# A change to a kernel

A Trainium2 kernel in raw Bass. Each change is traced through the code before it is run; then its result is given, and at the end why.

## The inputs

From the reference program:

~~~python
kernel_name = 'mk_seq_preln_d1_jaxref_r8_4cb5c0'
_drawn_inputs = setup_inputs
def setup_inputs(seed: int=0):
    np.random.seed(seed)
    _w = jnp.asarray
    def _L0_attn_setup():
        import jax, jax.numpy as jnp
        import numpy as np
        HEADS = 16
        DIM_HEAD = 64
        EPS = 1e-08
        key = jax.random.key(seed)
        ks = jax.random.split(key, 5)
        B, N, D = (2, 256, 128)
        inner = HEADS * DIM_HEAD
        return {'x': jax.random.normal(ks[0], (B, N, D), jnp.float32), 'Wq': jax.random.normal(ks[1], (D, inner), jnp.float32) * D ** (-0.5), 'Wkv': jax.random.normal(ks[2], (D, 2 * inner), jnp.float32) * D ** (-0.5), 'Wo': jax.random.normal(ks[3], (inner, D), jnp.float32) * inner ** (-0.5), 'bo': jax.random.normal(ks[4], (D,), jnp.float32) * 0.02}
    _L0_attn_in = _L0_attn_setup()
    def _L0_ffn_setup():
        import jax, jax.numpy as jnp
        import numpy as np
        E, H, I = (8, 128, 64)
        NG, TKG, TOPK = (4, 2, 4)
        SCALE = 2.5
        def _mlp(x, wg, wu, wd):
            return jax.nn.silu(x @ wg) * (x @ wu) @ wd
        key = jax.random.key(seed)
        ks = jax.random.split(key, 8)
        s = 0.02
        return {'hidden_states': jax.random.normal(ks[0], (32, 32, H), jnp.float32), 'gate_w': jax.random.normal(ks[1], (E, H), jnp.float32) * np.float32(np.sqrt(2.0 / H)), 'correction_bias': jnp.zeros((E,), jnp.float32), 'Wg': jax.random.normal(ks[2], (E, H, I), jnp.float32) * s, 'Wu': jax.random.normal(ks[3], (E, H, I), jnp.float32) * s, 'Wd': jax.random.normal(ks[4], (E, I, H), jnp.float32) * s, 'Wg_s': jax.random.normal(ks[5], (H, I), jnp.float32) * s, 'Wu_s': jax.random.normal(ks[6], (H, I), jnp.float32) * s, 'Wd_s': jax.random.normal(ks[7], (I, H), jnp.float32) * s}
    _L0_ffn_in = _L0_ffn_setup()
    _d = {'L0_attn_x': _L0_attn_in['x'], 'L0_attn_Wq': _L0_attn_in['Wq'], 'L0_attn_Wkv': _L0_attn_in['Wkv'], 'L0_attn_Wo': _L0_attn_in['Wo'], 'L0_attn_bo': _L0_attn_in['bo'], 'L0_ffn_gate_w': _L0_ffn_in['gate_w'], 'L0_ffn_correction_bias': _L0_ffn_in['correction_bias'], 'L0_ffn_Wg': _L0_ffn_in['Wg'], 'L0_ffn_Wu': _L0_ffn_in['Wu'], 'L0_ffn_Wd': _L0_ffn_in['Wd'], 'L0_ffn_Wg_s': _L0_ffn_in['Wg_s'], 'L0_ffn_Wu_s': _L0_ffn_in['Wu_s'], 'L0_ffn_Wd_s': _L0_ffn_in['Wd_s']}
    _x0 = _d['L0_attn_x']
    _d['L0_attn_x'] = jax.random.normal(jax.random.fold_in(jax.random.key(seed), 1), (4, 1024, 128), dtype=_x0.dtype)
    del _x0
    return _d
def setup_inputs(seed=0):
    import zlib
    import numpy as np
    out = dict(_drawn_inputs(seed))
    spreads = {'L0_ffn_correction_bias': (0.0, 0.8)}
    factors = {'L0_attn_bo': 2.799,
     'L0_ffn_gate_w': 8.0,
     'L0_ffn_Wg': 8.0,
     'L0_ffn_Wu': 8.0,
     'L0_ffn_Wd': 8.0,
     'L0_ffn_Wg_s': 8.0,
     'L0_ffn_Wu_s': 8.0,
     'L0_ffn_Wd_s': 8.0}
    for name, (base, spread) in spreads.items():
        noise = np.random.default_rng([zlib.crc32(name.encode()), seed]).standard_normal(out[name].shape)
        drawn = base * np.exp(spread * noise) if base else spread * noise
        out[name] = jnp.asarray(drawn.astype(out[name].dtype))
    for name, factor in factors.items():
        out[name] = (out[name] * factor).astype(out[name].dtype)
    return out
~~~

## The kernel

This version passes the check below. Parts that the changes do not touch are left out, as marked.

~~~python
from contextlib import ExitStack
import concourse.bass as bass
from concourse import mybir
from concourse.alu_op_type import AluOpType as ALU
F32 = mybir.dt.float32
F32R = mybir.dt.float32r
ACT = mybir.ActivationFunctionType
AX = mybir.AxisListType
P = 128
BANK = 512
LN_EPS = 1e-5
DEN_EPS = 1e-8
TOPK_EPS = 1e-20
ROUTED_SCALE = 2.5
TOPK, TOP_GROUPS = 4, 2
STEPS = 16
BLOCKS = STEPS // 2
P_SLOTS = 6
LAG_DOWN = 2
GROUPS = ((0, 7), (3, 4), (1, 6), (2, 5))
PLACES = ((0, 3), (1, 2), (0, 3), (1, 2))
UNITS = (("q", 0), ("q", 1), ("project", 0), ("k", 0), ("k", 1), ("v", 0), ("v", 1), ("project", 1))
LATER_X = {0: ((1, 0, False),), 1: ((1, 1, False),), 2: ((2, 0, False), (2, 1, True)), 3: ((3, 0, False),),
           7: ((3, 1, True),)}
PARTS = (("q", 0), ("q", 1), ("k", 0), ("k", 1))
MASKED = -3.0e38
def at_least(eng, sem, value):
    if isinstance(value, int) and value <= 0:
        return
    eng.wait_ge(sem, value)
def build(nc, x, Wq, Wkv, Wo, bo, gate_wT, bias, Wg, Wu, Wd, Wg_s, Wu_s, Wd_s, out):
    B, N, D = x.shape
    INNER = Wq.shape[1]
    DH = 64
    HP = INNER // P
    PAIRS = B * HP
    TB = N // P
    TILES = B * TB
    TT = TB // 2
    E, _, I = Wg.shape
    EI = E * I
    KD = EI // P
    NG = 4
    GS = E // NG
    QSCALE = float(DH) ** -0.5
    HALF = N // 2
    GT = HALF // P
# ... lines 48 to 50 left out
    SWAP_DMAS = 8
# ... lines 52 to 54 left out
    with ctx:
        def sb(name, shape, dt=F32):
            return ctx.enter_context(nc.sbuf_tensor(name, shape, dt))
        def pb(name, shape):
            return ctx.enter_context(nc.psum_tensor(name, shape, F32))
        def sem(name):
            return ctx.enter_context(nc.semaphore(name))
        ident = sb("ident", [P, P])
        later = sb("later", [P, P])
        earlier = sb("earlier", [P, E, E])
# ... lines 65 to 92 left out
        probsT = [sb(f"probsT{i}", [P, TB + 1, 2, P]) for i in range(3)]
# ... lines 94 to 124 left out
        s_ps = [pb(f"s_ps{i}", [P, N]) for i in range(2)]
        turned = pb("turned", [P, 2, BANK])
        t_ps = [turned[:, i, :] for i in range(2)]
        o_ps = pb("o_ps", [P, BANK])
        m_ps = pb("m_ps", [P, BANK])
# ... lines 130 to 144 left out
        normed_T = sem("normed_T")
        xT_ready = sem("xT_ready")
        rest_w_loaded = sem("rest_w_loaded")
        filled = sem("filled")
        high_ready = sem("high_ready")
        low_ready = sem("low_ready")
        wide_ready = sem("wide_ready")
        swapped = sem("swapped")
        v_filled = sem("v_filled")
        v_taken = sem("v_taken")
        s_ready = sem("s_ready")
        row_read = sem("row_read")
        max_ready = sem("max_ready")
        exp_done = sem("exp_done")
        den_summed = sem("den_summed")
        rden_ready = sem("rden_ready")
        scaled = sem("scaled")
        t_ready = sem("t_ready")
        t_taken = sem("t_taken")
        pv_done = sem("pv_done")
        o_taken = sem("o_taken")
        projected = sem("projected")
        added = sem("added")
        f_normed = sem("f_normed")
        f_T = sem("f_T")
        f_T_taken = sem("f_T_taken")
        f_T_low = sem("f_T_low")
        w_wide_loaded = sem("w_wide_loaded")
        w_high_ready = sem("w_high_ready")
        w_low_ready = sem("w_low_ready")
        f_logits = sem("f_logits")
        f_scores = sem("f_scores")
        g_link = sem("g_link")
        f_rtotal = sem("f_rtotal")
        f_weight = sem("f_weight")
        f_gates = sem("f_gates")
        f_up = sem("f_up")
# ... lines 182 to 191 left out
        block = ctx.enter_context(nc.Block())
        CONST_LOADS = 8
        FIRST_W, REST_W = 3, 3
        def half(c):
            return slice(c * HALF, (c + 1) * HALF)
        def tile_cols(t):
            return slice(t * P, (t + 1) * P)
        def all_groups(eng, group):
            groups = TILES // GT
            group(-1, 1, False, False, True)
            group(0, 0, True, False, True)
            group(1, 1, True, True, True)
            with eng.Fori(0, (groups - 4) // 2) as i:
                group(i * 2 + 2, 0, True, True, True)
                group(i * 2 + 3, 1, True, True, True)
            group(groups - 2, 0, True, True, True)
            group(groups - 1, 1, True, True, False)
            group(groups, 0, False, True, False)
        def before(g, j, cur, prev):
            if j >= LAG_DOWN:
                return (g, j - LAG_DOWN) if cur else None
            return (g - 1, j - LAG_DOWN + GT) if prev else None
        def tile_of(block, k):
            return GROUPS[block // 2 % 4][1 - k]
        def products(g):
            short, long = GROUPS[g]
            rest = [(j, 1, False, False) for j in range(short + 1, long + 1)]
            if short == 0:
                return [(0, 0, True, True), (0, 1, True, False)] + rest[:-1] + [(long, 1, False, True)]
            return [(0, None, True, False)] + rest + [(j, None, False, j == short) for j in range(1, short + 1)]
        def middle(g):
            columns = [2 if tile is None else 1 for _, tile, _, _ in products(g)]
            return min(k for k in range(len(columns)) if 2 * sum(columns[:k]) >= sum(columns))
        @block.sync
        def _(sp):
            def load_w(first, end, done):
                cols = slice(first, end)
                sp.dma_start(wqk[:, 0, cols], Wq[:, cols]).then_inc(done, 16)
                sp.dma_start(wqk[:, 1, cols], Wkv[:, cols]).then_inc(done, 16)
                sp.dma_start(wv[:, cols], Wkv[:, INNER:2 * INNER][:, cols]).then_inc(done, 16)
            for b in range(B):
                sp.dma_start(stream[:, b * TB:(b + 1) * TB, :],
                             x_t[:, b * TB:(b + 1) * TB, :]).then_inc(x_loaded[b], 16)
# ... lines 235 to 245 left out
            def swap(into, part, rows, cols, others):
                sp.dma_start(into[rows:rows + DH, 0:cols.stop - cols.start].bitcast(F32),
                             part[others:others + DH, cols].bitcast(F32)).then_inc(swapped, 16)
            for m in range(PAIRS):
                i = m % 2
                sp.wait_ge(low_ready, m * 4 + 2)
                for into, part in ((q_high_swap[i], q_high[i]), (q_low_swap[i], q_low[i])):
                    swap(into, part, 0, slice(0, N), DH)
                    swap(into, part, DH, slice(0, N), 0)
                sp.wait_ge(low_ready, m * 4 + 3)
                for into, part in ((k_high_swap[i], k_high[i]), (k_low_swap[i], k_low[i])):
                    swap(into, part, 0, half(0), DH)
                sp.wait_ge(low_ready, m * 4 + 4)
                for into, part in ((k_high_swap[i], k_high[i]), (k_low_swap[i], k_low[i])):
                    swap(into, part, DH, half(1), 0)
            sp.wait_ge(filled, PAIRS * 4)
            for c, w in ((0, Wg), (1, Wu)):
                sp.dma_start(w_wide[:, c * EI:(c + 1) * EI].rearrange("h (e i) -> h e i", e=E),
                             w.rearrange("e h i -> h e i")).then_inc(w_wide_loaded, 16)
        @block.gpsimd
        def _(pool):
# ... lines 267 to 277 left out
            def add_bo(b):
                pool.wait_ge(normed_ready, 2 * b + 2)
                nc.gpsimd.tensor_tensor(
                    stream[:, b * TB:(b + 1) * TB, :], stream[:, b * TB:(b + 1) * TB, :],
                    bo_all[:].unsqueeze(1).to_broadcast([P, TB, D]), ALU.add).then_inc(bo_added, 1)
            pool.wait_ge(w_loaded, CONST_LOADS * 16)
            add_bo(0)
            def scale(block, k):
                s = 2 * block + k
                t, pr = tile_of(block, k), probs[s % P_SLOTS]
                pool.wait_ge(rden_ready, block + 1)
                nc.gpsimd.tensor_scalar(pr[:, 0:(t + 1) * P], pr[:, 0:(t + 1) * P],
                                        rden[:, s % STEPS:s % STEPS + 1], 1.0,
                                        ALU.mult, ALU.mult).then_inc(scaled, 1)
            def split(m, what, c):
                i = PARTS.index((what, c))
                high, rest = (q_high, q_low) if what == "q" else (k_high, k_low)
                pool.wait_ge(wide_ready, (m - 1) * 4 + i + 1)
                nc.gpsimd.tensor_scalar(high[m % 2][:, half(c)], wide[i % 2][:], 1.0, 1.0,
                                        ALU.mult, ALU.mult).then_inc(high_ready, 1)
                pool.wait_ge(high_ready, m * 4 + i + 1)
                nc.gpsimd.tensor_tensor(rest[m % 2][:, half(c)], wide[i % 2][:],
                                        high[m % 2][:, half(c)].bitcast(F32), ALU.subtract).then_inc(low_ready, 1)
# ... lines 301 to 308 left out
            def weigh(g, par, j):
                n = g * GT + j
                pool.wait_ge(f_sig, n + 1)
                if j == 0:
                    pool.wait_ge(f_weight, g + 1)
                sg = sig[j % 2][:, 0:EI].rearrange("p (e i) -> p e i", e=E)
                nc.gpsimd.tensor_tensor(sg, sg, weight[par][:, j, :].unsqueeze(2).to_broadcast([P, E, I]),
                                        ALU.mult).then_inc(f_sigw, 1)
            def low_T(g, par):
                pool.wait_ge(f_T_taken, g + 1)
                nc.gpsimd.tensor_tensor(ffn_T_low[par], ffn_T[par], ffn_T_high[par].bitcast(F32),
                                        ALU.subtract).then_inc(f_T_low, 1)
            def group(g, par, cur, prev, nxt):
                if not cur and nxt:
                    low_T(g + 1, 1 - par)
                for j in range(GT):
                    if cur:
                        weigh(g, par, j)
                    if cur and nxt and j == 1:
                        low_T(g + 1, 1 - par)
            all_groups(pool, group)
        @block.scalar
        def _(sc):
            def take_xT(b, c, bank):
                sc.wait_ge(normed_T, b * 2 + c + 1)
                nc.scalar.copy(xT[:, b * N + c * HALF:b * N + (c + 1) * HALF], bank).then_inc(xT_ready, 1)
            def take_high(m, what, c, bank):
                sc.wait_ge(filled, m * 4 + PARTS.index((what, c)) + 1)
                high = (q_high if what == "q" else k_high)[m % 2]
                nc.scalar.activation(high[:, half(c)], bank, ACT.Copy,
                                     scale=QSCALE if what == "q" else 1.0).then_inc(high_ready, 1)
            def take_v(m, c, bank):
                sc.wait_ge(v_filled, m * 2 + c + 1)
                nc.scalar.copy(v[m % 2][:, c * 4:(c + 1) * 4, :],
                               bank.rearrange("p (t d) -> p t d", t=4)).then_inc(v_taken, 1)
            sc.wait_ge(var_ready, 1)
            nc.scalar.activation(std[:, 0:TB], var[:, 0:TB], ACT.Sqrt).then_inc(std_ready, 1)
            for c in range(2):
                take_xT(0, c, t_ps[c])
            sc.wait_ge(var_ready, 2)
            nc.scalar.activation(std[:, TB:TILES], var[:, TB:TILES], ACT.Sqrt).then_inc(std_ready, 1)
            for what, c in PARTS:
                take_high(0, what, c, first_bank[what, c])
            for c in range(2):
                take_v(0, c, first_bank["v", c])
            def exps(block, k):
                s, t = 2 * block + k, tile_of(block, k)
                at_least(sc, t_ready, s - P_SLOTS + 1)
                sc.wait_ge(max_ready, s + 1)
                nc.scalar.activation(probs[s % P_SLOTS][:, 0:(t + 1) * P], s_ps[k][:, 0:(t + 1) * P],
                                     ACT.Exp, bias=neg_max[:, s % STEPS:s % STEPS + 1],
                                     accum_out=exp_sum[:, s % STEPS:s % STEPS + 1]).then_inc(exp_done, 1)
            def take_T(block, k):
                group, t = block // 2, tile_of(block, k)
                row = GROUPS[group % 4][0] + 1 if k == 0 else 0
                at_least(sc, pv_done, group - 2)
                sc.wait_ge(t_ready, 2 * block + k + 1)
                nc.scalar.copy(
                    probsT[group % 3][:, row:row + t + 1, block % 2, :].rearrange("p j (r q) -> p r j q", r=2),
                    turned[:, :, 0:(t + 1) * DH].rearrange("p r (j q) -> p r j q", q=DH)).then_inc(t_taken, 1)
            def take_wide(m, what, c):
                i = PARTS.index((what, c))
                sc.wait_ge(filled, m * 4 + i + 1)
                at_least(sc, low_ready, m * 4 + i - 1)
                nc.scalar.activation(wide[i % 2][:], m_ps[:], ACT.Copy,
                                     scale=QSCALE if what == "q" else 1.0).then_inc(wide_ready, 1)
            def take_heads(n, c):
                sc.wait_ge(pv_done, n * 4 + 2 * (c + 1))
                at_least(sc, projected, (n - 1) * 2 + c + 1)
                nc.scalar.copy(heads[:, half(c)], o_ps[:]).then_inc(o_taken, 1)
            def take_unit(n, e):
                what, c = UNITS[e]
                if what in "qk" and n + 1 < PAIRS:
                    take_wide(n + 1, what, c)
                if what == "v" and n + 1 < PAIRS:
                    take_v(n + 1, c, m_ps[:])
                if n == 0:
                    for b, c, units_bank in LATER_X.get(e, ()):
                        take_xT(b, c, m_ps[:] if units_bank else o_ps[:])
            for n in range(PAIRS):
                for e in range(BLOCKS):
                    block = n * BLOCKS + e
                    if block > 0:
                        exps(block - 1, 1)
                        take_unit(*divmod(block - 1, BLOCKS))
                    if n > 0 and e % 4 == 0:
                        take_heads(n - 1, e // 4)
                    if block >= 2:
                        take_T(block - 2, 0)
                    exps(block, 0)
                    if block >= 2:
                        take_T(block - 2, 1)
                    if n == PAIRS - 1 and e == 4:
                        sc.wait_ge(w_wide_loaded, 2 * 16)
                        nc.scalar.copy(w_high[:], w_wide).then_inc(w_high_ready, 1)
            end = PAIRS * BLOCKS
            exps(end - 1, 1)
            take_heads(PAIRS - 1, 0)
            for block in (end - 2, end - 1):
                for k in range(2):
                    take_T(block, k)
            take_heads(PAIRS - 1, 1)
            sc.wait_ge(var_ready, 3)
            nc.scalar.activation(std[:, 0:TILES - TB], var[:, 0:TILES - TB],
                                 ACT.Sqrt).then_inc(std_ready, 1)
            def route_copy(g, par):
                sc.wait_ge(f_T, g + 1)
                at_least(sc, f_up, (g - 1) * GT)
                nc.scalar.copy(ffn_T[par], t_ps[0][:])
                nc.scalar.copy(ffn_T_high[par], t_ps[0][:]).then_inc(f_T_taken, 1)
            def route_score(g, par):
                at_least(sc, f_weight, g - 1)
                nc.scalar.activation(scores[par][:].rearrange("p t e -> p (t e)"),
                                     logits_ps, ACT.Sigmoid).then_inc(f_scores, 1)
            def expert(g, j):
                n, k = g * GT + j, j % 2
                sc.wait_ge(f_gates, n + 1)
                at_least(sc, f_silu, n - 1)
                nc.scalar.activation(sig[k][:, 0:EI], s_ps[k][:, 0:EI], ACT.Sigmoid).then_inc(f_sig, 1)
            def expert_shared(g, j):
                n, k = g * GT + j, j % 2
                nc.scalar.activation(sig[k][:, EI:EI + I], sh_ps[k][:, 0:I],
                                     ACT.Sigmoid).then_inc(f_sig_shared, 1)
            def expert_T(g, j):
                n, k = g * GT + j, j % 2
                at_least(sc, f_down, n - 1)
                sc.wait_ge(f_actT, n + 1)
                nc.scalar.copy(actT[k][:, 0:EI], t_ps[0][:])
                nc.scalar.copy(actT[k][0:I, EI:EI + P], sh_ps[k][0:I, 2 * I:2 * I + P])\
                    .then_inc(f_actT_taken, 1)
            def group(g, par, cur, prev, nxt):
                if not cur and nxt:
                    route_copy(g + 1, 1 - par)
                    sc.wait_ge(var_ready, 4)
                    nc.scalar.activation(std[:, TILES - TB:TILES], var[:, TILES - TB:TILES],
                                         ACT.Sqrt).then_inc(std_ready, 1)
                    sc.wait_ge(f_logits, 1)
                    route_score(g + 1, 1 - par)
                for j in range(GT):
# ... lines 448 to 452 left out
                    if cur:
                        sc.wait_ge(f_up, g * GT + j + 1)
                    if cur and nxt and j == 1:
                        route_score(g + 1, 1 - par)
# ... lines 457 to 462 left out
            def store(g, par):
                sc.wait_ge(f_result, g * GT + GT)
                sc.dma_start(out_t[:, bass.ds(g * GT, GT), :],
                             result[par].rearrange("p (t d) -> p t d", d=D)).then_inc(stored[par], 16)
            all_groups(sc, group)
            for done in stored:
                sc.wait_ge(done, TILES // GT // 2 * 16)
        @block.vector
        def _(dve):
            links = [0]
            def link(ins):
                links[0] += 1
                ins.then_inc(stat_link, 1)
                dve.wait_ge(stat_link, links[0])
            def spread(first, end):
                some = slice(first, end)
                me, mo = stats[:, some, 1], stats[:, some, 4]
                nc.vector.tensor_tensor(mean2[:, some], me, mo, ALU.add)
                nc.vector.tensor_tensor(diff[:, some], me, mo, ALU.subtract)
                link(nc.vector.tensor_tensor(m2[:, some], stats[:, some, 2], stats[:, some, 5], ALU.add))
                nc.vector.tensor_scalar(mean[:, some], mean2[:, some], 0.5, None, ALU.mult)
                link(nc.vector.scalar_tensor_tensor(var[:, some], diff[:, some], 0.25, diff[:, some],
                                                    ALU.mult, ALU.mult))
                link(nc.vector.scalar_tensor_tensor(var[:, some], m2[:, some], 1.0 / D, var[:, some],
                                                    ALU.mult, ALU.add))
                nc.vector.tensor_scalar(var[:, some], var[:, some], LN_EPS, None, ALU.add)\
                    .then_inc(var_ready, 1)
            def statistics(tiles):
                for t in tiles:
                    last = nc.vector.bn_stats(stats[:, t, :], stream[:, t, :])
                return last
            def normalise(b, c):
                at_least(dve, normed_T, 2 * b + c - 1)
                for t in range(4 * c, 4 * c + 4):
                    tile = b * TB + t
                    last = nc.vector.tensor_scalar(normed[:, t, :], stream[:, tile, :],
                                                   mean[:, tile:tile + 1], rstd[:, tile:tile + 1],
                                                   ALU.subtract, ALU.mult)
                last.then_inc(normed_ready, 1)
            def low(m, what, c, bank):
                dve.wait_ge(high_ready, m * 4 + PARTS.index((what, c)) + 1)
                high, rest = (q_high, q_low) if what == "q" else (k_high, k_low)
                nc.vector.scalar_tensor_tensor(
                    rest[m % 2][:, half(c)], bank, QSCALE if what == "q" else 1.0,
                    high[m % 2][:, half(c)].bitcast(F32), ALU.mult, ALU.subtract).then_inc(low_ready, 1)
            dve.wait_ge(x_loaded[0], 16)
            link(statistics(range(TB)))
# ... lines 510 to 514 left out
            for b in range(1, B):
                dve.wait_ge(x_loaded[b], 16)
                last = statistics(range(b * TB, (b + 1) * TB))
            link(last)
            spread(TB, TILES)
            dve.wait_ge(std_ready, 2)
            link(nc.vector.reciprocal(rstd[:, TB:TILES], std[:, TB:TILES]))
            for what, c in PARTS:
                low(0, what, c, first_bank[what, c])
            dve.wait_ge(consts_done, 1)
            def row_max(block, k):
                s = 2 * block + k
                dve.wait_ge(s_ready, s + 1)
                nc.vector.tensor_reduce(neg_max[:, s % STEPS:s % STEPS + 1], s_ps[k][:], AX.X, ALU.max, negate=True)\
                    .then_inc(row_read, 1)
            def mask(block, k):
                dve.wait_ge(row_read, 2 * block + k + 1)
                diagonal = s_ps[k][:, tile_cols(tile_of(block, k))]
                nc.vector.tensor_tensor(diagonal, diagonal, later[:], ALU.add).then_inc(max_ready, 1)
            def denominators(block):
                e = block % BLOCKS
                dve.wait_ge(exp_done, 2 * block + 2)
                nc.vector.tensor_scalar(den[:, 2 * e:2 * e + 2], exp_sum[:, 2 * e:2 * e + 2], DEN_EPS, None,
                                        ALU.add).then_inc(den_summed, 1)
            def invert(block):
                e = block % BLOCKS
                dve.wait_ge(den_summed, block + 1)
                nc.vector.reciprocal(rden[:, 2 * e:2 * e + 2], den[:, 2 * e:2 * e + 2]).then_inc(rden_ready, 1)
            def add(n, c):
                b = n // HP
                dve.wait_ge(projected, n * 2 + c + 1)
                dve.wait_ge(bo_added, b + 1)
                twos = slice(0, 4, 3) if c == 0 else slice(1, 3)
                dst = stream[:].rearrange("p (u t) d -> p u t d", t=4)[:, 2 * b:2 * b + 2, twos, :]
                nc.vector.tensor_tensor(dst, m_ps[:].rearrange("p (u t d) -> p u t d", u=2, t=2), dst,
                                        ALU.add).then_inc(added, 1)
            def norm_group(g, par):
                at_least(dve, f_T, g - 1)
                for j in range(GT):
                    tile = g * GT + j
                    if isinstance(tile, int):
                        src = stream[:, tile, :]
                        mu, rs = mean[:, tile:tile + 1], rstd[:, tile:tile + 1]
                    else:
                        src = stream[:, bass.ds(tile, 1), :].rearrange("p a d -> p (a d)")
                        mu, rs = mean[:, bass.ds(tile, 1)], rstd[:, bass.ds(tile, 1)]
                    last = nc.vector.tensor_scalar(ffn_in[par][:, j, :], src, mu, rs,
                                                   ALU.subtract, ALU.mult)
                last.then_inc(f_normed, 1)
            for n in range(PAIRS):
                for e in range(BLOCKS):
                    block = n * BLOCKS + e
                    if n == 0:
                        for b, c, _ in LATER_X.get(e, ()):
                            normalise(b, c)
                    if n == PAIRS - 1 and e < 6:
                        statistics(range(4 * e, 4 * e + 4))
                    row_max(block, 0)
                    if block > 0:
                        denominators(block - 1)
                    mask(block, 0)
                    if block > 0:
                        invert(block - 1)
                    row_max(block, 1)
                    mask(block, 1)
                    if UNITS[e][0] == "project" and n > 0:
                        add(n - 1, UNITS[e][1])
                    if n == PAIRS - 1 and e == 6:
                        dve.wait_ge(w_high_ready, 1)
                        nc.vector.tensor_tensor(w_low[:], w_wide, w_high[:].bitcast(F32),
                                                ALU.subtract).then_inc(w_low_ready, 1)
            denominators(PAIRS * BLOCKS - 1)
            invert(PAIRS * BLOCKS - 1)
            spread(0, TILES - TB)
            dve.wait_ge(std_ready, 3)
            link(nc.vector.reciprocal(rstd[:, 0:TILES - TB], std[:, 0:TILES - TB]))
            norm_group(0, 0)
            norm_group(1, 1)
            add(PAIRS - 1, 0)
            add(PAIRS - 1, 1)
            dve.wait_ge(added, 2 * PAIRS)
            link(statistics(range(TILES - TB, TILES)))
            spread(TILES - TB, TILES)
            dve.wait_ge(std_ready, 4)
            link(nc.vector.reciprocal(rstd[:, TILES - TB:TILES], std[:, TILES - TB:TILES]))
            def then(g, step, ins):
                ins.then_inc(g_link, 1)
                dve.wait_ge(g_link, g * ROUTE_LINKS + step)
            def compare(g, step, values, n, tie, above, lower):
                other = values.unsqueeze(2).to_broadcast([P, GT, n, n])
                own = values.unsqueeze(3).to_broadcast([P, GT, n, n])
                nc.vector.tensor_tensor(above[:], other, own, ALU.is_gt)
                then(g, step, nc.vector.tensor_tensor(tie[:], other, own, ALU.is_equal))
                then(g, step + 1, nc.vector.tensor_tensor(
                    tie[:], tie[:], lower.unsqueeze(1).to_broadcast([P, GT, n, n]), ALU.mult))
            def rank(g, step, tie, above, rank_):
                then(g, step, nc.vector.tensor_tensor(above[:], above[:], tie[:], ALU.add))
                then(g, step + 1, nc.vector.tensor_reduce(rank_[:], above[:], AX.X, ALU.add))
            ROUTE_LINKS = 15
            by_group = biased[:].rearrange("p t (g s) -> p t g s", s=GS)
            def route_groups(g, par):
                dve.wait_ge(f_scores, g + 1)
                then(g, 1, nc.vector.tensor_tensor(
                    biased[:], scores[par][:], bias_all[:].unsqueeze(1).to_broadcast([P, GT, E]), ALU.add))
                then(g, 2, nc.vector.tensor_tensor(group_score[:], by_group[:, :, :, 0],
                                                   by_group[:, :, :, 1], ALU.add))
                compare(g, 3, group_score[:], NG, tie_g, above_g, earlier[:, 0:NG, 0:NG])
                rank(g, 5, tie_g, above_g, rank_g)
            def route_experts(g, par):
                then(g, 7, nc.vector.tensor_scalar(keep_g[:], rank_g[:], float(TOP_GROUPS), None,
                                                   ALU.is_lt))
                then(g, 8, nc.vector.tensor_tensor(
                    choice[:].rearrange("p t (g s) -> p t g s", s=GS), by_group,
                    keep_g[:].unsqueeze(3).to_broadcast([P, GT, NG, GS]), ALU.mult))
                compare(g, 9, choice[:], E, tie_e, above_e, earlier[:])
            def route_ranks(g, par):
                rank(g, 11, tie_e, above_e, rank_e)
            def route_weights(g, par):
                then(g, 13, nc.vector.scalar_tensor_tensor(picked[:], rank_e[:], float(TOPK),
                                                           scores[par][:], ALU.is_lt, ALU.mult))
                then(g, 14, nc.vector.tensor_reduce(total[:], picked[:], AX.X, ALU.add))
                then(g, 15, nc.vector.tensor_scalar(total[:], total[:], TOPK_EPS, None, ALU.add))
                nc.vector.reciprocal(rtotal[:], total[:]).then_inc(f_rtotal, 1)
                dve.wait_ge(f_rtotal, g + 1)
                at_least(dve, f_sigw, (g - 1) * GT)
                nc.vector.scalar_tensor_tensor(weight[par][:], picked[:], ROUTED_SCALE,
                                               rtotal[:].unsqueeze(2).to_broadcast([P, GT, E]),
                                               ALU.mult, ALU.mult).then_inc(f_weight, 1)
            def activate(g, j):
                n, k = g * GT + j, j % 2
                dve.wait_ge(f_sigw, n + 1)
                at_least(dve, f_actT, n - 1)
                nc.vector.tensor_tensor(act[k][:, 0:EI], s_ps[k][:, 0:EI], sig[k][:, 0:EI], ALU.mult)
                dve.wait_ge(f_sig_shared, n + 1)
                nc.vector.tensor_tensor(act[k][:, EI:EI + I], sh_ps[k][:, 0:I],
                                        sig[k][:, EI:EI + I], ALU.mult).then_inc(f_silu, 1)
                dve.wait_ge(f_silu, n + 1)
                nc.vector.tensor_tensor(act[k][:, 0:EI], s_ps[k][:, EI:2 * EI], act[k][:, 0:EI], ALU.mult)
                nc.vector.tensor_tensor(act[k][:, EI:EI + I], sh_ps[k][:, I:2 * I],
                                        act[k][:, EI:EI + I], ALU.mult).then_inc(f_act, 1)
            def finish(g, par, j):
                n = g * GT + j
                dve.wait_ge(f_down, n + 1)
                if j == 0:
                    at_least(dve, stored[par], (g >> 1) * 16)
                if isinstance(n, int):
                    src = stream[:, n, :]
                else:
                    src = stream[:, bass.ds(n, 1), :].rearrange("p a d -> p (a d)")
                nc.vector.tensor_tensor(result[par][:, tile_cols(j)], t_ps[1][:, 0:P], src, ALU.add)\
                    .then_inc(f_result, 1)
            def group(g, par, cur, prev, nxt):
                if not cur and nxt:
                    route_groups(g + 1, 1 - par)
# ... lines 669 to 688 left out
        def _(pe):
            pe.wait_ge(consts_done, 1)
            def transpose_x(b, c, bank):
                pe.wait_ge(normed_ready, 2 * b + c + 1)
                for j in range(4):
                    last = nc.tensor.transpose(bank[:, tile_cols(j)], normed[:, 4 * c + j, :], ident[:])
                last.then_inc(normed_T, 1)
            def fill_first(what, c):
                w = wqk[:, "qk".index(what), 0:P]
                nc.tensor.matmul(first_bank[what, c], w, xT[:, half(c)], start=True, stop=True)\
                    .then_inc(filled, 1)
            def fill(m, what, c):
                w, first = wqk[:, "qk".index(what), :], m // HP * N + c * HALF
                for a in range(2):
                    rows, cols = slice(a * DH, (a + 1) * DH), slice(m % HP * P + a * DH, m % HP * P + (a + 1) * DH)
                    last = nc.tensor.matmul(m_ps[rows, :], w[:, cols], xT[:, first:first + HALF],
                                            start=True, stop=True)
                last.then_inc(filled, 1)
            def in_columns(bank, four, by):
                for j in range(4):
                    for a in range(2):
                        rows = slice(a * DH, (a + 1) * DH)
                        last = nc.tensor.matmul(bank[rows, tile_cols(j)], four[:, j * P + a * DH:j * P + (a + 1) * DH],
                                                by, start=True, stop=True)
                return last
            def fill_v_first(c, bank):
                for j in range(4):
                    last = nc.tensor.matmul(bank[:, tile_cols(j)], xT[:, tile_cols(4 * c + j)],
                                            wv[:, 0:P], start=True, stop=True)
                last.then_inc(v_filled, 1)
            def fill_v(m, c):
                first = m // HP * N + c * HALF
                in_columns(m_ps, xT[:, first:first + HALF], wv[:, tile_cols(m % HP)]).then_inc(v_filled, 1)
            def project(n, c):
                pe.wait_ge(o_taken, n * 2 + c + 1)
                in_columns(m_ps, heads[:, half(c)], wo[:, n % HP, :]).then_inc(projected, 1)
            def scores_of(block, slot):
                n, s, t, h = block // BLOCKS, 2 * block + slot, tile_of(block, slot), block % 2
                i = n % 2
                if block % BLOCKS == 0 and slot == 0:
                    pe.wait_ge(swapped, (n + 1) * SWAP_DMAS * 16)
                at_least(pe, exp_done, s - 1)
                three = ((q_high, q_high_swap, k_high, k_high_swap), (q_low, q_low_swap, k_high, k_high_swap),
                         (q_high, q_high_swap, k_low, k_low_swap))
                for k, (queries, q_swap, keys, k_swap) in enumerate(three):
                    for c in range(2):
                        rows = slice(c * DH, (c + 1) * DH)
                        qs = (queries if c == h else q_swap)[i][rows, tile_cols(t)]
                        ks = keys[i][rows, half(c)] if c == h else k_swap[i][rows, :]
                        last = nc.tensor.matmul(s_ps[slot][:, half(c)], qs, ks, start=(k == 0), stop=(k == 2))
                last.then_inc(s_ready, 1)
            def transposes(block, k):
                slot = (2 * block + k) % P_SLOTS
                pe.wait_ge(scaled, 2 * block + k + 1)
                at_least(pe, t_taken, 2 * block + k)
                for j in range(tile_of(block, k) + 1):
                    for r in range(2):
                        rows = slice(r * DH, (r + 1) * DH)
                        last = nc.tensor.transpose(turned[:, r, j * DH:(j + 1) * DH],
                                                   probs[slot][rows, tile_cols(j)], ident[rows, rows])
                last.then_inc(t_ready, 1)
            def values(group, second):
                n, g = divmod(group, 4)
                (short, _), (a, b) = GROUPS[g], PLACES[g]
                every, some = products(g), (slice(middle(g), None) if second else slice(0, middle(g)))
                buf = probsT[group % 3]
                if not second:
                    pe.wait_ge(t_taken, 4 * group + 4)
                    pe.wait_ge(v_taken, n * 2 + 2)
                    if g % 2 == 0:
                        at_least(pe, o_taken, n * 2 + g // 2)
                    if group == 0:
                        pe.wait_ge(xT_ready, 7)
                for j, tile, start, stop in every[some]:
                    if tile is None:
                        rows, places = slice(j, j + short + 2, short + 1), slice(a, b + 1, b - a)
                    elif tile == 0:
                        rows, places = slice(j, j + 1), slice(a, a + 1)
                    else:
                        rows, places = slice(short + 1 + j, short + 2 + j), slice(b, b + 1)
                    for h in range(2):
                        last = nc.tensor.matmul(
                            o_ps[h * DH:(h + 1) * DH, :].rearrange("p (t q) -> p t q", q=P)[:, places, :],
                            v[n % 2][:, j, h * DH:(h + 1) * DH], buf[:, rows, h, :], start=start, stop=stop)
                if second:
                    last.then_inc(pv_done, 1)
            def unit(n, e):
                what, c = UNITS[e]
                fills = n + 1 < PAIRS
                if (what, c) == ("q", 0) and fills:
                    if n > 1:
# ... lines 780 to 784 left out
                if (what, c) == ("k", 0) and fills:
                    if n > 0:
                        pe.wait_ge(added, 2 * n - 1)
                    else:
                        pe.wait_ge(xT_ready, 6)
                if what in "qk" and fills:
                    fill(n + 1, what, c)
                if what == "v" and fills:
                    if c == 0:
                        pe.wait_ge(wide_ready, n * 4 + 4)
                    else:
                        pe.wait_ge(v_taken, n * 2 + 3)
                    fill_v(n + 1, c)
                if what == "project" and n > 0:
                    if fills and c == 0:
                        pe.wait_ge(wide_ready, n * 4 + 2)
                    elif fills:
                        pe.wait_ge(v_taken, n * 2 + 4)
                    else:
                        pe.wait_ge(added, 2 * n - 2 + c)
                    project(n - 1, c)
# ... lines 806 to 838 left out
            for block in (end, end + 1):
                for k in range(2):
                    transposes(block - 2, k)
                values((block - 4) // 2, block % 2 == 1)
            pe.wait_ge(added, 2 * PAIRS - 2)
            project(PAIRS - 1, 0)
            values(PAIRS * 4 - 1, False)
            values(PAIRS * 4 - 1, True)
            pe.wait_ge(added, 2 * PAIRS - 1)
            project(PAIRS - 1, 1)
            def route_T(g, par):
                pe.wait_ge(f_normed, g + 1)
                at_least(pe, f_actT_taken, (g - 1) * GT - 1)
                for j in range(GT):
                    last = nc.tensor.transpose(t_ps[0][:, tile_cols(j)], ffn_in[par][:, j, :], ident[:])
                last.then_inc(f_T, 1)
            def route_logits(g, par):
                pe.wait_ge(f_T_taken, g + 1)
                for j in range(GT):
                    last = nc.tensor.matmul(logits_ps[:, j * E:(j + 1) * E], ffn_T[par][:, tile_cols(j)],
                                            wgate[:], start=True, stop=True)
                return last
            def wide(g, par, j, c):
                k, cols = j % 2, slice(c * EI, (c + 1) * EI)
                high, rest = ffn_T_high[par][:, tile_cols(j)], ffn_T_low[par][:, tile_cols(j)]
                nc.tensor.matmul(s_ps[k][:, cols], high, w_high[:, cols], start=True, stop=False)
                nc.tensor.matmul(s_ps[k][:, cols], high, w_low[:, cols], start=False, stop=False)
                return nc.tensor.matmul(s_ps[k][:, cols], rest, w_high[:, cols], start=False, stop=True)
            def gates(g, par, j):
                n = g * GT + j
                if j == 0:
                    pe.wait_ge(f_T_low, g + 1)
                at_least(pe, f_silu, n - 1)
                wide(g, par, j, 0).then_inc(f_gates, 1)
            def ups(g, par, j, route):
                n, k = g * GT + j, j % 2
                at_least(pe, f_act, n - 1)
                wide(g, par, j, 1)
                at_least(pe, f_actT_taken, n - 1)
                if route:
                    route_logits(g + 1, 1 - par)
                nc.tensor.matmul(sh_ps[k][:, 0:2 * I], ffn_T[par][:, tile_cols(j)], wshared[:],
                                 start=True, stop=True).then_inc(f_up, 1)
            def act_T(g, j, routed):
                n, k = g * GT + j, j % 2
                pe.wait_ge(f_act, n + 1)
                at_least(pe, f_actT_taken, n)
                at_least(pe, f_T_taken, routed)
                for b in range(KD):
                    nc.tensor.transpose(t_ps[0][:, tile_cols(b)], act[k][:, tile_cols(b)], ident[:])
                nc.tensor.transpose(sh_ps[k][0:I, 2 * I:2 * I + P], act[k][:, EI:EI + I], ident[:])\
                    .then_inc(f_actT, 1)
            def down(g, j):
                n, k = g * GT + j, j % 2
                pe.wait_ge(f_actT_taken, n + 1)
                at_least(pe, f_result, n)
                for b in range(KD):
                    nc.tensor.matmul(t_ps[1][:, 0:P], actT[k][:, tile_cols(b)], wd[:, b, :],
                                     start=(b == 0), stop=False)
                nc.tensor.matmul(t_ps[1][:, 0:P], actT[k][0:I, EI:EI + P], wd[0:I, KD, :],
                                 start=False, stop=True).then_inc(f_down, 1)
            def group(g, par, cur, prev, nxt):
                if not cur and nxt:
                    route_T(g + 1, 1 - par)
                    pe.wait_ge(added, 2 * PAIRS)
                    route_logits(g + 1, 1 - par).then_inc(f_logits, 1)
                    pe.wait_ge(f_scores, 1)
# ... lines 906 to 919 left out
_INS = ["L0_attn_x", "L0_attn_Wq", "L0_attn_Wkv", "L0_attn_Wo", "L0_attn_bo", "L0_ffn_gate_w",
        "L0_ffn_correction_bias", "L0_ffn_Wg", "L0_ffn_Wu", "L0_ffn_Wd", "L0_ffn_Wg_s",
        "L0_ffn_Wu_s", "L0_ffn_Wd_s"]
def kernel(**inputs):
# ... lines 924 to 928 left out
    for name in _INS:
# ... lines 930 to 934 left out
        args.append(nc.dram_tensor(f"in_{name}", a.shape, mybir.dt.from_np(a.dtype),
                                   kind="ExternalInput").ap())
    out = nc.dram_tensor("out", inputs["L0_attn_x"].shape, F32, kind="ExternalOutput").ap()
# ... lines 938 to 941 left out
~~~

## The check

Each version is built for the chip and then run in the instruction-level simulator with its race detector on. The run must end, and the outputs must be finite and agree with the reference within bounds. A version can fail by a data race, a semaphore race, a deadlock, NaN or inf, wrong values, a read of memory that it has not written, or a refusal by the build. The simulator fills memory that was never written with NaN and refuses most reads of bytes that still belong to an earlier tile. The race detector takes semaphore waits and drains, with what follows from them, as order. Queue order serves between TensorE's matmuls and transposes, except in the row-tile case below; on another engine it does not order a compute instruction's write after an earlier compute instruction's read, whatever the distance. It also counts as data races, when nothing orders them, two engines on one PSUM bank and 32-partition quadrant, reads included; two matmuls from different row tiles of one tiling mode into one bank and quadrant; and two Pool instructions in which different Q7 cores both read or both write the same 16 partitions, the cores being counted from each operand's start partition. A wait on an engine's compute instruction covers its earlier compute instructions. Most reads of SBUF or PSUM bytes last written under another tensor's name are refused, padding included.

## Change 1, to the kernel above

~~~diff
--- before.py
+++ after.py
@@ -160,7 +160,8 @@
         rden_ready = sem("rden_ready")
         scaled = sem("scaled")
         t_ready = sem("t_ready")
-        t_taken = sem("t_taken")
+        long_taken = sem("long_taken")
+        short_taken = sem("short_taken")
         pv_done = sem("pv_done")
         o_taken = sem("o_taken")
         projected = sem("projected")
@@ -358,14 +359,14 @@
                 nc.scalar.activation(probs[s % P_SLOTS][:, 0:(t + 1) * P], s_ps[k][:, 0:(t + 1) * P],
                                      ACT.Exp, bias=neg_max[:, s % STEPS:s % STEPS + 1],
                                      accum_out=exp_sum[:, s % STEPS:s % STEPS + 1]).then_inc(exp_done, 1)
-            def take_T(block, k):
-                group, t = block // 2, tile_of(block, k)
-                row = GROUPS[group % 4][0] + 1 if k == 0 else 0
+            def take_long(block):
+                group, (short, long) = block // 2, GROUPS[block // 2 % 4]
                 at_least(sc, pv_done, group - 2)
-                sc.wait_ge(t_ready, 2 * block + k + 1)
+                sc.wait_ge(t_ready, 2 * block + 1)
                 nc.scalar.copy(
-                    probsT[group % 3][:, row:row + t + 1, block % 2, :].rearrange("p j (r q) -> p r j q", r=2),
-                    turned[:, :, 0:(t + 1) * DH].rearrange("p r (j q) -> p r j q", q=DH)).then_inc(t_taken, 1)
+                    probsT[group % 3][:, short + 1:short + long + 2, block % 2, :]
+                    .rearrange("p j (r q) -> p r j q", r=2),
+                    turned[:, :, 0:(long + 1) * DH].rearrange("p r (j q) -> p r j q", q=DH)).then_inc(long_taken, 1)
             def take_wide(m, what, c):
                 i = PARTS.index((what, c))
                 sc.wait_ge(filled, m * 4 + i + 1)
@@ -388,25 +389,20 @@
             for n in range(PAIRS):
                 for e in range(BLOCKS):
                     block = n * BLOCKS + e
-                    if block > 0:
-                        exps(block - 1, 1)
-                        take_unit(*divmod(block - 1, BLOCKS))
                     if n > 0 and e % 4 == 0:
                         take_heads(n - 1, e // 4)
                     if block >= 2:
-                        take_T(block - 2, 0)
+                        take_long(block - 2)
                     exps(block, 0)
-                    if block >= 2:
-                        take_T(block - 2, 1)
+                    take_unit(n, e)
+                    exps(block, 1)
                     if n == PAIRS - 1 and e == 4:
                         sc.wait_ge(w_wide_loaded, 2 * 16)
                         nc.scalar.copy(w_high[:], w_wide).then_inc(w_high_ready, 1)
             end = PAIRS * BLOCKS
-            exps(end - 1, 1)
             take_heads(PAIRS - 1, 0)
             for block in (end - 2, end - 1):
-                for k in range(2):
-                    take_T(block, k)
+                take_long(block)
             take_heads(PAIRS - 1, 1)
             sc.wait_ge(var_ready, 3)
             nc.scalar.activation(std[:, 0:TILES - TB], var[:, 0:TILES - TB],
@@ -531,6 +527,14 @@
                 dve.wait_ge(row_read, 2 * block + k + 1)
                 diagonal = s_ps[k][:, tile_cols(tile_of(block, k))]
                 nc.vector.tensor_tensor(diagonal, diagonal, later[:], ALU.add).then_inc(max_ready, 1)
+            def take_short(block):
+                group, short = block // 2, GROUPS[block // 2 % 4][0]
+                at_least(dve, pv_done, group - 2)
+                dve.wait_ge(t_ready, 2 * block + 2)
+                nc.vector.tensor_scalar(
+                    probsT[group % 3][:, 0:short + 1, block % 2, :].rearrange("p j (r q) -> p r j q", r=2),
+                    turned[:, :, 0:(short + 1) * DH].rearrange("p r (j q) -> p r j q", q=DH), 1.0, None,
+                    ALU.mult).then_inc(short_taken, 1)
             def denominators(block):
                 e = block % BLOCKS
                 dve.wait_ge(exp_done, 2 * block + 2)
@@ -577,6 +581,8 @@
                         invert(block - 1)
                     row_max(block, 1)
                     mask(block, 1)
+                    if block >= 2:
+                        take_short(block - 2)
                     if UNITS[e][0] == "project" and n > 0:
                         add(n - 1, UNITS[e][1])
                     if n == PAIRS - 1 and e == 6:
@@ -585,6 +591,8 @@
                                                 ALU.subtract).then_inc(w_low_ready, 1)
             denominators(PAIRS * BLOCKS - 1)
             invert(PAIRS * BLOCKS - 1)
+            for block in (PAIRS * BLOCKS - 2, PAIRS * BLOCKS - 1):
+                take_short(block)
             spread(0, TILES - TB)
             dve.wait_ge(std_ready, 3)
             link(nc.vector.reciprocal(rstd[:, 0:TILES - TB], std[:, 0:TILES - TB]))
@@ -740,7 +748,10 @@
             def transposes(block, k):
                 slot = (2 * block + k) % P_SLOTS
                 pe.wait_ge(scaled, 2 * block + k + 1)
-                at_least(pe, t_taken, 2 * block + k)
+                if k == 0:
+                    at_least(pe, short_taken, block)
+                else:
+                    pe.wait_ge(long_taken, block + 1)
                 for j in range(tile_of(block, k) + 1):
                     for r in range(2):
                         rows = slice(r * DH, (r + 1) * DH)
@@ -753,7 +764,8 @@
                 every, some = products(g), (slice(middle(g), None) if second else slice(0, middle(g)))
                 buf = probsT[group % 3]
                 if not second:
-                    pe.wait_ge(t_taken, 4 * group + 4)
+                    pe.wait_ge(long_taken, 2 * group + 2)
+                    pe.wait_ge(short_taken, 2 * group + 2)
                     pe.wait_ge(v_taken, n * 2 + 2)
                     if g % 2 == 0:
                         at_least(pe, o_taken, n * 2 + g // 2)
~~~

### Trace

1. The diff, hunk by hunk.
 - Semaphores: `t_taken` goes; `long_taken` and `short_taken` come.
 - ScalarE: `take_T(block, k)` becomes `take_long(block)`, reading both banks of `turned` and writing `probsT[group % 3]` rows short+1 to short+long+1.
 - ScalarE loop: was `exps(block-1,1)`, `take_unit(block-1)`, heads, `take_T(·,0)`, `exps(block,0)`, `take_T(·,1)`. Now heads, `take_long(block-2)`, `exps(block,0)`, `take_unit(block)`, `exps(block,1)`. The tail drops one `exps` and the short takes.
 - VectorE: new `take_short(block)`, `turned` to `probsT` rows 0 to short; called after `mask(block, 1)`, with two calls in the tail.
 - TensorE `transposes`: k=0 waits `short_taken >= block`, k=1 waits `long_taken >= block+1`.
 - TensorE `values`: waits both at 2*group+2.

2. Shapes. `tile_of(block, 0)` is `GROUPS[..][1]`, the long tile; k=1 gives the short one. Old k=0 rows began at short+1 and numbered long+1, ending before short+long+2, the new slice. Group 0 (0,7): long rows 1..8, short row 0. Group 3 (2,5): long rows 3..8, short 0..2. Each fills the TB+1 = 9 rows without overlap. The short source for t=0 is `turned[:, :, 0:64]`, giving [P,2,1,64] on both sides. The results match the old copies.

3. Is the VectorE instruction legal? It has one PSUM input, an fp32 SBUF output and partitions in dim 0 on both sides. The Trainium skill allows VectorE to read PSUM and limits it to one PSUM tensor input; there is one. The operand has three free dims, as the ScalarE copy had. Multiplying by 1.0 keeps the value. No SBUF or PSUM is added, and the semaphore total grows by one.

4. Can `transposes(block, 0)` overwrite columns still being read, or meet a reader in a bank? For block 5 it waits `short_taken >= 5`, so `take_short(4)` is done. The reader `take_long(4)` has no direct wait here, but `transposes(4, 1)` waited `long_taken >= 5` earlier on the same queue. Both readers are finished.

5. `transposes(5, 1)` waits `long_taken >= 6`, which is `take_long(5)`; `take_short(4)` was covered in step 4. For block 0, k=0 has no wait and k=1 waits for 1, from `take_long(0)`, which itself waits `t_ready >= 1`. The chain starts.

6. Do ScalarE and VectorE read the same bank together? `take_long(5)` waits `t_ready >= 11`, from `transposes(5,0)`, issued only after `take_short(4)`. `take_short(5)` waits `t_ready >= 12`, from `transposes(5,1)`, issued only after `take_long(5)`. The two readers alternate through TensorE, so the bank rule that counts read against read is kept.

7. `probsT` reuse. DVE in group 3 writes rows 0..2 of buffer 0, and ScalarE wrote rows 1 and 2 in group 0. `at_least(dve, pv_done, 1)` waits for `values(0, True)`, behind the `values(0, False)` waits `long_taken >= 2` and `short_taken >= 2`. Write after write and write after read are both closed. The same holds for `take_long`. Groups 0 to 2 are first writes, and `values` waits for both takes of blocks 2g and 2g+1 before reading.

8. Each semaphore has one incrementing engine in order: `long_taken` from ScalarE, `short_taken` from VectorE. No wait can be met by a mixture.

9. `exps` order. The s sequence was (b-1,1), (b,0) and is still 2b, 2b+1. `exp_done >= s-1` in `scores_of` keeps its meaning. Slot reuse: `exps(block,1)` waits `t_ready >= 2*block-4`, which is `transposes(block-3,1)`, the last reader of that slot. `exp_sum` and `neg_max` turn over after 16 steps and are covered by the `t_ready`/`scaled`/`rden_ready` chain and by `s_ready`.

10. Did a wait vanish that protected `m_ps`? `fill(n+1,"q",1)` prints no own wait for the take of ("q",0), though lines are left out there; if there is none, the order comes from some later ScalarE event. `take_unit(block-1)` still precedes `take_long(block-2)`, `exps(block,0)` and the heads, and now also precedes `exps(block-1,1)`. A former cover from `t_taken >= 2*(block-1)` becomes `short_taken >= block-1`, which reaches `take_long(block-2)` through `t_ready`. Cover of `take_unit` only grows. What that old count lost is `exps(block,0)`, and its `s_ps` reader is protected separately by `exp_done`.

11. Can moving `take_unit(n,e)` before `exps(block,1)` close a cycle? `take_unit` needs TensorE's unit of the same block. A cycle exists if TensorE puts `scores_of(block+1,1)` (which waits `exp_done >= 2*block+2`) ahead of `unit(block)`. The TensorE main loop is left out, so this cannot be read. For ("k",0) at e=3, `added >= 2*n-1` comes from `add(n-1,0)` in DVE's e=2; at n=0, `xT_ready >= 6` comes from `take_unit` of e=0..2. In DVE, `normalise` comes first in its iteration. None of these printed waits needs `exps(block,1)`.

12. Does `take_short` block DVE? In iteration b it waits for `transposes(b-2,1)`, needing `scaled` of block b-2, whose `invert` ran in iteration b-1, and `take_long(b-2)`, at the head of ScalarE's iteration b. It sits after `mask(b,1)`, so both `exps` of block b can proceed. `transposes(b-1,0)`, one iteration later by the printed tail, needs `take_short(b-2)`. No cycle appears.

13. Values and heads. `values` of group g starts at TensorE block 2g+4 by the pattern of the tail; its last short take is in DVE iteration 2g+3. `take_heads(n-1,1)` at e=4 waits `pv_done >= 4n`, reached at block 8n+3. `values(4n,False)` at block 8n+4 waits `o_taken >= 2n`, from that same take at the head of the ScalarE iteration. These fit.

14. Tail. `transposes(end-2,0)` wants `short_taken >= end-2`, from `take_short(end-3)` in DVE's last iteration. `transposes(end-1,0)` wants end-1, from the tail's `take_short(end-2)`, which follows `denominators` and `invert`, and all `exps` were issued in the loop. `take_short(end-1)` waits `t_ready >= 2*end`, whose long take is in ScalarE's tail before `take_heads(PAIRS-1,1)`. Final counts reach end for the last `values`.

15. FFN reuse of `turned`. `route_T` writes `t_ps[0]` after `f_normed`, raised by DVE after both tail takes, and `values` had waited for `long_taken`. `w_high` is copied after one more `exps`, and its load waits on `filled`, behind the swaps' `low_ready` waits on the same queue; no cycle there.

16. Weighing. The printed lines show no race, lost write or wrong row. The riskiest new access is the VectorE read of `turned` beside ScalarE's, closed by `pe.wait_ge(long_taken, block + 1)` together with `at_least(pe, short_taken, block)`. What stays open is a deadlock from the unseen place of `unit` among the `scores_of` calls. A pass is expected.

Verdict before the run: it passes the check (chance of passing: 79 in 100).

### Result

The version passed the check. It also gave the right result on a Trainium2 chip.

## Why change 1 passed

A near version failed with a data race:

~~~text
PsumBankConflict: PSUM bank conflict (core 0): Activation READ(turned) and the earlier PE WRITE(turned) both use PSUM bank 4, partitions 0-31, and nothing orders them: the earlier instruction is PE instruction #113 and engine Activation is only synchronized with PE instructions through #94.
Prior Instruction I-10524 :  PE Matmult out=[dt.float32@turned_set+384:[[1024, 128], [1, 64]]] in=[dt.float32@ident_set:[[128, 64], [1, 64]], dt.float32@probs2_set+768:[[1024, 64], [1, 128]]] start_tensor_calc=True stop_tensor_calc=True is_transpose=True tile_size=(64, 128) tile_position=(0, 0) 
[cut]
~~~

From that version to this one (the hunks that bear on the fault; 5 others are left out):

~~~diff
--- before.py
+++ after.py
@@ -214,6 +215,4 @@
         def tile_of(block, k):
             return GROUPS[block // 2 % 4][1 - k]
-        def place_in_turned(block, k):
-            return tile_of(block, 0) if k else 0
         def products(g):
             short, long = GROUPS[g]
@@ -361,12 +360,12 @@
                                      ACT.Exp, bias=neg_max[:, s % STEPS:s % STEPS + 1],
                                      accum_out=exp_sum[:, s % STEPS:s % STEPS + 1]).then_inc(exp_done, 1)
-            def take_T(block, k):
-                group, t, first = block // 2, tile_of(block, k), place_in_turned(block, k)
-                row = GROUPS[group % 4][0] + 1 if k == 0 else 0
+            def take_long(block):
+                group, (short, long) = block // 2, GROUPS[block // 2 % 4]
                 at_least(sc, pv_done, group - 2)
-                sc.wait_ge(t_ready, 2 * block + k + 1)
+                sc.wait_ge(t_ready, 2 * block + 1)
                 nc.scalar.copy(
-                    probsT[group % 3][:, row:row + t + 1, block % 2, :].rearrange("p j (r q) -> p r j q", r=2),
-                    turned[:, :, first * DH:(first + t + 1) * DH].rearrange("p r (j q) -> p r j q", q=DH)).then_inc(t_taken, 1)
+                    probsT[group % 3][:, short + 1:short + long + 2, block % 2, :]
+                    .rearrange("p j (r q) -> p r j q", r=2),
+                    turned[:, :, 0:(long + 1) * DH].rearrange("p r (j q) -> p r j q", q=DH)).then_inc(long_taken, 1)
             def take_wide(m, what, c):
                 i = PARTS.index((what, c))
@@ -394,10 +393,8 @@
                         take_heads(n - 1, e // 4)
                     if block >= 2:
-                        take_T(block - 2, 0)
+                        take_long(block - 2)
                     exps(block, 0)
                     take_unit(n, e)
                     exps(block, 1)
-                    if block >= 2:
-                        take_T(block - 2, 1)
                     if n == PAIRS - 1 and e == 4:
                         sc.wait_ge(w_wide_loaded, 2 * 16)
@@ -532,4 +528,12 @@
                 diagonal = s_ps[k][:, tile_cols(tile_of(block, k))]
                 nc.vector.tensor_tensor(diagonal, diagonal, later[:], ALU.add).then_inc(max_ready, 1)
+            def take_short(block):
+                group, short = block // 2, GROUPS[block // 2 % 4][0]
+                at_least(dve, pv_done, group - 2)
+                dve.wait_ge(t_ready, 2 * block + 2)
+                nc.vector.tensor_scalar(
+                    probsT[group % 3][:, 0:short + 1, block % 2, :].rearrange("p j (r q) -> p r j q", r=2),
+                    turned[:, :, 0:(short + 1) * DH].rearrange("p r (j q) -> p r j q", q=DH), 1.0, None,
+                    ALU.mult).then_inc(short_taken, 1)
             def denominators(block):
                 e = block % BLOCKS
@@ -739,13 +747,14 @@
                 last.then_inc(s_ready, 1)
             def transposes(block, k):
-                slot, first = (2 * block + k) % P_SLOTS, place_in_turned(block, k)
+                slot = (2 * block + k) % P_SLOTS
                 pe.wait_ge(scaled, 2 * block + k + 1)
-                at_least(pe, t_taken, 2 * block + k if k else 2 * block - 1)
+                if k == 0:
+                    at_least(pe, short_taken, block)
+                else:
+                    pe.wait_ge(long_taken, block + 1)
                 for j in range(tile_of(block, k) + 1):
-                    if k == 0 and block > 0 and j == place_in_turned(block - 1, 1):
-                        pe.wait_ge(t_taken, 2 * block)
                     for r in range(2):
                         rows = slice(r * DH, (r + 1) * DH)
-                        last = nc.tensor.transpose(turned[:, r, (first + j) * DH:(first + j + 1) * DH],
+                        last = nc.tensor.transpose(turned[:, r, j * DH:(j + 1) * DH],
                                                    probs[slot][rows, tile_cols(j)], ident[rows, rows])
                 last.then_inc(t_ready, 1)
~~~

The easiest place to break is `turned`, where every tile now starts at column 0. TensorE writes both banks and two engines read them. `transposes(b, 0)` needs `at_least(pe, short_taken, block)`, and `transposes(b, 1)` needs `pe.wait_ge(long_taken, block + 1)`. Each write therefore follows the previous reader. Each reader waits on `t_ready` for its own tile, so the ScalarE and VectorE reads also alternate.

The near version placed short tiles from the long one's last column block on and waited only `2 * block - 1` before the next long tile. It asked for `t_taken` of `2 * block` only at `j == place_in_turned(block - 1, 1)`. The columns differed, but the bank was the same. In the message, offset 384 in `turned` and 768 in `probs2` both give j = 6. The likely pair is `transposes(1, 0)` and `take_T(0, 1)`. There the short tile sits at column block 7, so j = 0 to 6 were written after `t_taken` 1 only, while ScalarE could still read the short tile.

The deciding rule is in the stated check and the message: two engines on one bank and 32-partition quadrant conflict unless ordered. The Trainium skill's PSUM page agrees: disjoint columns of a bank still collide, reads against reads included.

The trace in hindsight. The forecast was right. Steps 4 to 6 decided it: they walk blocks 4 and 5 and close write against read and read against read in `turned`, both banks. Recounting the waits, buffer rows and tail gives the same numbers; Step 11 rested on the left-out TensorE main loop, where the place of `unit` among the `scores_of` calls is not printed. The pass settles that doubt: no deadlock was met in the simulator, and the separate chip run gave the right result. Step 13 took its block numbers from the pattern of the printed tail.

To carry over. When the reads of a shared PSUM tile are divided between two engines, check for each write that every earlier reader of that bank and quadrant has been waited for, and that the two readers are ordered with each other; separate columns do not help.
